# A change to a kernel

A Trainium2 kernel in Tile for eight cores. Each change is traced through the code before it is run; then its result is given, and at the end why.

## The reference

~~~python
import numpy as np
import jax
import jax.numpy as jnp
def _softmax(x, axis=-1):
    return jax.nn.softmax(x, axis=axis)
def _gelu(x):
    return jax.nn.gelu(x, approximate=True)
def _silu(x):
    return jax.nn.silu(x)
def _sigmoid(x):
    return jax.nn.sigmoid(x)
def _layernorm(x, axis=-1, eps=1e-05):
    m = jnp.mean(x, axis=axis, keepdims=True)
    v = jnp.var(x, axis=axis, keepdims=True)
    return (x - m) / jnp.sqrt(v + eps)
def _scatter_add(tgt, idx, src, axis=0):
    return tgt.at[idx].add(src)
def _segment_sum(src, seg, n):
    return jax.ops.segment_sum(src, seg, n)
kernel_name = 'mk_adj_resnorm_d1_adj_r2_4501f5'
def setup_float32(seed: int=0):
    np.random.seed(seed)
    _w = jnp.asarray
    def _rec_inputs():
        import jax
        import jax.numpy as jnp
        _gk = jax.random.key(0)
        x = -9.806e-05 + 1 * jax.random.normal(jax.random.fold_in(_gk, 1), (8192, 128), jnp.float32)
        _w = (1.0 + jnp.arange(8192, dtype=jnp.float32)) ** (-0.5)
        _w = _w / _w.mean()
        _pij = jnp.clip(0.00195312 * _w[:, None] * _w[None, :], 0.0, 1.0)
        _a = jax.random.uniform(jax.random.fold_in(_gk, 2), (8192, 8192)) < _pij
        _af = _a.astype(jnp.float32)
        adj = _af
        return (x, adj)
    x, adj = _rec_inputs()
    def _L0_gnn_setup():
        import jax, jax.numpy as jnp
        import numpy as np
        N, IN, H, C = (2048, 128, 4, 32)
        HC = H * C
        EDGE_P = 0.008
        def _linear_params(key, fan_in, fan_out, bias=True):
            k1, k2 = jax.random.split(key)
            lim = 1.0 / np.sqrt(fan_in)
            W = jax.random.uniform(k1, (fan_in, fan_out), jnp.float32, -lim, lim)
            if not bias:
                return W
            b = jax.random.uniform(k2, (fan_out,), jnp.float32, -lim, lim)
            return (W, b)
        def _transformer_conv(x, adj, Wq, bq, Wk, bk, Wv, bv, Ws, bs, Wb):
            n = x.shape[0]
            q = (x @ Wq + bq).reshape(n, H, C)
            k = (x @ Wk + bk).reshape(n, H, C)
            v = (x @ Wv + bv).reshape(n, H, C)
            attn = jnp.einsum('nhc,mhc->hnm', q, k) / np.float32(np.sqrt(C))
            mask = adj == 0.0
            neg = jnp.where(mask[None], -jnp.inf, attn)
            m = jnp.max(neg, axis=-1, keepdims=True)
            all_inf = jnp.isneginf(m)
            e = jnp.where(mask[None], 0.0, jnp.exp(neg - jnp.where(all_inf, 0.0, m)))
            denom = jnp.sum(e, axis=-1, keepdims=True)
            alpha = e / jnp.where(denom == 0.0, 1.0, denom)
            out = jnp.einsum('hnm,mhc->hnc', alpha, v)
            out = jnp.transpose(out, (1, 2, 0)).reshape(n, C * H)
            x_r = x @ Ws + bs
            beta = jax.nn.sigmoid(jnp.concatenate([out, x_r, out - x_r], axis=-1) @ Wb)
            return beta * x_r + (1.0 - beta) * out
        key = jax.random.key(0)
        ks = jax.random.split(key, 7)
        x = jax.random.normal(ks[0], (N, IN), jnp.float32)
        adj = (jax.random.uniform(ks[1], (N, N)) < EDGE_P).astype(jnp.float32)
        Wq, bq = _linear_params(ks[2], IN, HC)
        Wk, bk = _linear_params(ks[3], IN, HC)
        Wv, bv = _linear_params(ks[4], IN, HC)
        Ws, bs = _linear_params(ks[5], IN, HC)
        Wb = _linear_params(ks[6], 3 * HC, 1, bias=False)
        return dict(x=x, adj=adj, Wq=Wq, bq=bq, Wk=Wk, bk=bk, Wv=Wv, bv=bv, Ws=Ws, bs=bs, Wb=Wb)
    _L0_gnn_all = _L0_gnn_setup()
    _L0_gnn_in = {k: v for k, v in _L0_gnn_all.items() if k in ('Wq', 'bq', 'Wk', 'bk', 'Wv', 'bv', 'Ws', 'bs', 'Wb')}
    del _L0_gnn_all
    return {'x': x, 'adj': adj, 'L0_gnn_Wq': _L0_gnn_in['Wq'], 'L0_gnn_bq': _L0_gnn_in['bq'], 'L0_gnn_Wk': _L0_gnn_in['Wk'], 'L0_gnn_bk': _L0_gnn_in['bk'], 'L0_gnn_Wv': _L0_gnn_in['Wv'], 'L0_gnn_bv': _L0_gnn_in['bv'], 'L0_gnn_Ws': _L0_gnn_in['Ws'], 'L0_gnn_bs': _L0_gnn_in['bs'], 'L0_gnn_Wb': _L0_gnn_in['Wb']}
def reference_float32(x, adj, L0_gnn_Wq, L0_gnn_bq, L0_gnn_Wk, L0_gnn_bk, L0_gnn_Wv, L0_gnn_bv, L0_gnn_Ws, L0_gnn_bs, L0_gnn_Wb):
    import jax
    import jax.numpy as jnp
    def _L0_gnn_ref(x, adj, Wq, bq, Wk, bk, Wv, bv, Ws, bs, Wb):
        import jax, jax.numpy as jnp
        import numpy as np
        N, IN, H, C = (2048, 128, 4, 32)
        HC = H * C
        EDGE_P = 0.008
        def _linear_params(key, fan_in, fan_out, bias=True):
            k1, k2 = jax.random.split(key)
            lim = 1.0 / np.sqrt(fan_in)
            W = jax.random.uniform(k1, (fan_in, fan_out), jnp.float32, -lim, lim)
            if not bias:
                return W
            b = jax.random.uniform(k2, (fan_out,), jnp.float32, -lim, lim)
            return (W, b)
        def _transformer_conv(x, adj, Wq, bq, Wk, bk, Wv, bv, Ws, bs, Wb):
            n = x.shape[0]
            q = (x @ Wq + bq).reshape(n, H, C)
            k = (x @ Wk + bk).reshape(n, H, C)
            v = (x @ Wv + bv).reshape(n, H, C)
            attn = jnp.einsum('nhc,mhc->hnm', q, k) / np.float32(np.sqrt(C))
            mask = adj == 0.0
            neg = jnp.where(mask[None], -jnp.inf, attn)
            m = jnp.max(neg, axis=-1, keepdims=True)
            all_inf = jnp.isneginf(m)
            e = jnp.where(mask[None], 0.0, jnp.exp(neg - jnp.where(all_inf, 0.0, m)))
            denom = jnp.sum(e, axis=-1, keepdims=True)
            alpha = e / jnp.where(denom == 0.0, 1.0, denom)
            out = jnp.einsum('hnm,mhc->hnc', alpha, v)
            out = jnp.transpose(out, (1, 2, 0)).reshape(n, C * H)
            x_r = x @ Ws + bs
            beta = jax.nn.sigmoid(jnp.concatenate([out, x_r, out - x_r], axis=-1) @ Wb)
            return beta * x_r + (1.0 - beta) * out
        return _transformer_conv(x, adj, Wq, bq, Wk, bk, Wv, bv, Ws, bs, Wb)
    x = _layernorm(x + _L0_gnn_ref(x, adj, L0_gnn_Wq, L0_gnn_bq, L0_gnn_Wk, L0_gnn_bk, L0_gnn_Wv, L0_gnn_bv, L0_gnn_Ws, L0_gnn_bs, L0_gnn_Wb), axis=-1)
    return x
_drawn_inputs = setup_float32
def setup_float32(seed=0):
    import zlib
    import numpy as np
    out = dict(_drawn_inputs(seed))
    spreads = {}
    factors = {'L0_gnn_bq': 21.456, 'L0_gnn_bk': 64.0}
    for name, (base, spread) in spreads.items():
        noise = np.random.default_rng([zlib.crc32(name.encode()), seed]).standard_normal(out[name].shape)
        drawn = base * np.exp(spread * noise) if base else spread * noise
        out[name] = jnp.asarray(drawn.astype(out[name].dtype))
    for name, factor in factors.items():
        out[name] = (out[name] * factor).astype(out[name].dtype)
    return out
def setup_inputs():
    return {k: jnp.asarray(v).astype(jnp.bfloat16) for k, v in setup_float32(0).items()}
def reference(**inputs):
    out = reference_float32(**{k: v.astype(jnp.float32) for k, v in inputs.items()})
    return jax.tree.map(lambda v: v.astype(jnp.bfloat16), out)
~~~

## The kernel

This version passes the check below.

~~~python
import math
import concourse.bass as bass
import concourse.tile as tile
from concourse import mybir
BF = mybir.dt.bfloat16
F32 = mybir.dt.float32
I32 = mybir.dt.int32
ALU = mybir.AluOpType
ACT = mybir.ActivationFunctionType
AX = mybir.AxisListType
N, D, H, C = 8192, 128, 4, 32
R = N // 8
RT = 64
SCALE = 1.0 / math.sqrt(C)
SAFE = 75.0
A, B, L, M = (64, 2), (32, 1), (64, 4), (32, 2)
ROWS = [
    [[(None, 16)]] * 4,
    [[(None, 16)], [(None, 8), (A, 8)], [(A, 16)], [(B, 16)]],
    [[(None, 12), (A, 4)], [(A, 8), (B, 8)], [(B, 16)], [(L, 16)]],
    [[(None, 8), (A, 8)], [(B, 16)], [(L, 16)], [(L, 16)]],
    [[(None, 8), (A, 8)], [(B, 16)], [(L, 16)], [(M, 16)]],
    [[(None, 4), (A, 12)], [(B, 16)], [(L, 16)], [(M, 16)]],
    [[(None, 4), (A, 4), (B, 8)], [(L, 16)], [(M, 16)], [(M, 16)]],
    [[(None, 4), (A, 4), (B, 8)], [(L, 16)], [(M, 16)], [(M, 16)]],
]
PASSES = [(0, 7), (1, 6), (2, 5), (3, 4)]
def input_shard_spec():
    return {}
def kernel(tc, ins, outs):
    nc = tc.nc
    out = outs[0]
    pid = nc.partition_id()
    x, adj = ins["x"], ins["adj"]
    x_own = x[:, :].rearrange("(r c) f -> c r f", c=8)[bass.ds(pid, 1)]
    adj_own = adj[:, :].rearrange("(r c) m -> c r m", c=8)[bass.ds(pid, 1)]
    PS = bass.MemoryType.PSUM
    with tc.tile_pool(name="const", bufs=1) as cp:
        W = {}
        xoT = cp.tile([128, 1, R], BF, name="xoT")
        K = cp.tile([128, 64, 128], BF, name="K")
        xT = K[:].rearrange("p (o b) f -> p o (b f)", o=1)
        def load_x(i):
            nc.sync.dma_start_transpose(out=xT[:, :, i * 1024 : (i + 1) * 1024], in_=x[i * 1024 : (i + 1) * 1024, :])
        load_x(0)
        bvb4 = cp.tile([128, 8, 2, C], BF, name="bvb4")
        bvf = bvb4[:].rearrange("p (b h) k c -> p b (h k c)", b=4)
        bq = cp.tile([128, 1], BF, name="bq")
        for k in ("Wq", "Wk", "Wv"):
            W[k] = cp.tile([128, 128], BF, name=k)
            nc.scalar.dma_start(out=W[k][:], in_=ins["L0_gnn_" + k][:, :])
            if k == "Wq":
                nc.scalar.dma_start(out=bq[:], in_=ins["L0_gnn_bq"][:].rearrange("(p o) -> p o", o=1))
        nc.gpsimd.dma_start(
            out=bvf[:, 0, :], in_=ins["L0_gnn_bv"][:].rearrange("(o p) -> o p", o=1).broadcast_to([128, 128])
        )
        kT = cp.tile([128, N], BF, name="kT")
        qT = cp.tile([128, R], BF, name="qT")
        Q = cp.tile([128, H, R], BF, name="Q")
        nc.vector.memset(Q[:], 0.0)
        V = cp.tile([128, 64, 2, 96], BF, name="V")
        nc.gpsimd.memset(V[:, 0:16, :, 32:64], 1.0)
        iot = cp.tile([128, 128], F32, name="iot")
        nc.gpsimd.iota(iot[:], pattern=[[1, 128]], base=0, channel_multiplier=-1, allow_small_or_imprecise_dtypes=True)
        ident = cp.tile([128, 128], F32, name="ident")
        tri = cp.tile([128, 128], BF, name="tri")
        onesm = cp.tile([128, 128], BF, name="onesm")
        nc.gpsimd.tensor_copy(out=bvf[:, 1:4, :], in_=bvf[:, 0:1, :].broadcast_to([128, 3, 128]))
        nc.gpsimd.memset(V[:, 16:32, :, 32:64], 1.0)
        vals = cp.tile([128, 448], BF, name="vals")
        vals32 = cp.tile([128, 448], BF, name="vals32")
        nc.gpsimd.memset(vals32[:], 0.0)
        nc.gpsimd.memset(vals[:], 0.0)
        slots = cp.tile([128, 1, 64, 2], BF, name="slots")
        nc.gpsimd.iota(slots[:, 0], pattern=[[1, 64], [0, 2]], base=1, channel_multiplier=0, allow_small_or_imprecise_dtypes=True)
        VS = [cp.tile([128, 4, 2, 96], BF, name=f"VS{i}") for i in range(9)]
        xo = cp.tile([128, 8, 128], BF, name="xo")
        xrh = cp.tile([128, 8, 128], F32, name="xrh")
        base = cp.tile([128, 8, 128], F32, name="base")
        c23 = cp.tile([128, 8], F32, name="c23")
        w13 = cp.tile([128, 1, 128], F32, name="w13")
        mhalf = cp.tile([128, 8], F32, name="mhalf")
        vcol = {32: 0, 64: 0}
        def epilogue(nat, ts, fs, where, quick=False):
            nt = len(ts)
            sl = slice(ts[0], ts[-1] + 1, ts[1] - ts[0] if nt > 1 else 1)
            rec = fs.tile([128, nt, H], F32, name="rec")
            o = fs.tile([128, nt, C, H], F32, name="o")
            nc.vector.tensor_scalar(
                out=rec[:].rearrange("p t (a k) -> p t a k", k=2),
                in0=nat[:, :, :, 32:96].rearrange("p t a (k c) -> p t a k c", k=2)[:, :, :, :, 0],
                scalar1=1e-36, scalar2=None, op0=ALU.max,
            )
            nc.vector.reciprocal(out=rec[:], in_=rec[:])
            for k in range(2):
                nc.vector.tensor_tensor(
                    out=o[:].rearrange("p t c (a k) -> p t a c k", k=2)[:, :, :, :, k],
                    in0=nat[:, :, :, 96 * k : 96 * k + 32],
                    in1=rec[:].rearrange("p t (a k o) -> p t a k o", k=2, o=1)[:, :, :, k, :].broadcast_to([128, nt, 2, C]),
                    op=ALU.mult,
                )
            of = o[:].rearrange("p t c h -> p t (c h)")
            t1 = fs.tile([128, nt, 128], F32, name="t1")
            y = fs.tile([128, nt, 128], F32, name="y")
            lg = fs.tile([128, nt], F32, name="lg")
            for i in range(nt):
                nc.vector.scalar_tensor_tensor(
                    out=t1[:, i, :], in0=of[:, i, :], scalar=1.0, in1=w13[:, 0, :], op0=ALU.mult, op1=ALU.mult,
                    accum_out=lg[:, i : i + 1],
                )
            th = fs.tile([128, nt], F32, name="th")
            for i, t in enumerate(ts):
                nc.scalar.activation(
                    out=th[:, i : i + 1], in_=lg[:, i : i + 1], func=ACT.Tanh, scale=0.5, bias=c23[:, t : t + 1]
                )
            nc.vector.scalar_tensor_tensor(out=t1[:], in0=of, scalar=-0.5, in1=xrh[:, sl, :], op0=ALU.mult, op1=ALU.add)
            nc.vector.scalar_tensor_tensor(out=y[:], in0=of, scalar=0.5, in1=base[:, sl, :], op0=ALU.mult, op1=ALU.add)
            yield
            mv = fs.tile([128, nt, nc.vector.BN_AGGR_DIM], F32, name="mv")
            st = fs.tile([128, nt, nc.vector.BN_STATS_DIM], F32, name="st")
            rs = fs.tile([128, nt], F32, name="rs")
            for i in range(nt):
                nc.vector.scalar_tensor_tensor(
                    out=y[:, i, :], in0=t1[:, i, :], scalar=th[:, i : i + 1], in1=y[:, i, :], op0=ALU.mult, op1=ALU.add
                )
            for i in range(nt):
                nc.vector.bn_stats(out=st[:, i, :], in_=y[:, i, :])
            for i in range(nt):
                nc.vector.bn_aggr(out=mv[:, i, :], in_=st[:, i, :])
            nc.vector.tensor_scalar(out=rs[:], in0=mv[:, :, 1], scalar1=1e-5, scalar2=None, op0=ALU.add)
            nc.gpsimd.tensor_tensor(out=rs[:], in0=rs[:], in1=mhalf[:, 0:nt], op=ALU.pow)
            yield
            if not quick:
                yield
                yield
            for i, t in enumerate(ts):
                nc.vector.tensor_scalar(
                    out=where(t), in0=y[:, i, :], scalar1=mv[:, i, 0:1], scalar2=rs[:, i : i + 1],
                    op0=ALU.subtract, op1=ALU.mult,
                )
        with tc.tile_pool(name="sp", bufs=2, space=PS) as sp, tc.tile_pool(name="kb", bufs=1, space=PS) as kb, tc.tile_pool(
            name="vb", bufs=1, space=PS
        ) as vb, tc.tile_pool(name="mb", bufs=1, space=PS) as mb, tc.tile_pool(name="ap", bufs=1, space=PS) as ap, tc.tile_pool(
            name="adjp", bufs=13
        ) as jp, tc.tile_pool(name="ep", bufs=7) as ep, tc.tile_pool(name="gp", bufs=2) as gpool, tc.tile_pool(
            name="fs", bufs=1
        ) as fs:
            def col2(out, lhsT, rhs, start, stop):
                for i in range(2):
                    nc.tensor.matmul(
                        out(i), lhsT=lhsT(i), rhs=rhs(i), start=start, stop=stop, tile_position=(0, 64 * i)
                    )
            def col4(out, lhsT, rhs, start, stop):
                for i in range(4):
                    nc.tensor.matmul(
                        out(i), lhsT=lhsT(i), rhs=rhs(i), start=start, stop=stop, tile_position=(0, 32 * i)
                    )
            def values(v):
                v = v.rearrange("p b h f -> p (b h) f")
                return v.rearrange("p a (k c) -> p a k c", c=32)[:, :, 0:3:2, :]
            def own_rows(t, eng):
                eng.tensor_copy(
                    out=xoT[:, :, t * 128 : (t + 1) * 128],
                    in_=xT[:, 0, t * 1024 : (t + 1) * 1024].rearrange("p (r c) -> p c r", c=8)[:, bass.ds(pid, 1), :],
                )
            def project_q(c0, c1, eng):
                p = mb.tile([128, 512], F32, name="m")
                col2(
                    lambda c: p[64 * c : 64 * c + 64, 0 : c1 - c0], lambda c: W["Wq"][:, 64 * c : 64 * c + 64],
                    lambda c: xoT[:, 0, c0:c1], True, True,
                )
                if c0 == 0:
                    for h in range(H):
                        hs = slice(32 * h, 32 * h + 32)
                        nc.vector.tensor_scalar(
                            out=Q[hs, h, c0:c1], in0=p[hs, 0 : c1 - c0], scalar1=bq[hs], scalar2=None, op0=ALU.add
                        )
                nc.vector.tensor_scalar(out=qT[:, c0:c1], in0=p[:, 0 : c1 - c0], scalar1=bq[:], scalar2=None, op0=ALU.add)
                for h in range(H if c0 else 0):
                    eng.tensor_copy(out=Q[32 * h : 32 * h + 32, h, c0:c1], in_=qT[32 * h : 32 * h + 32, c0:c1])
            def late_consts():
                for v in VS:
                    nc.gpsimd.memset(v[:, :, :, 32:64], 1.0)
                nc.gpsimd.memset(mhalf[:], -0.5)
                W["Ws"] = cp.tile([128, 128], BF, name="Ws")
                nc.gpsimd.dma_start(out=W["Ws"][:], in_=ins["L0_gnn_Ws"][:, :])
                nc.gpsimd.dma_start(
                    out=bsb[:, 0, :], in_=ins["L0_gnn_bs"][:].rearrange("(o p) -> o p", o=1).broadcast_to([128, 128])
                )
                nc.gpsimd.dma_start(
                    out=wb[:], in_=ins["L0_gnn_Wb"][:, :].rearrange("(a f) o -> o a f", a=3).broadcast_to([128, 3, 128])
                )
            bsb = cp.tile([128, 1, 128], BF, name="bsb")
            bsh = cp.tile([128, 1, 128], F32, name="bsh")
            wb = cp.tile([128, 3, 128], BF, name="wb")
            w23 = cp.tile([128, 1, 128], F32, name="w23")
            def skip_path(i):
                if i == 0:
                    nc.gpsimd.tensor_scalar(out=bsh[:], in0=bsb[:], scalar1=0.5, scalar2=None, op0=ALU.mult)
                    nc.gpsimd.tensor_tensor(out=w13[:, 0, :], in0=wb[:, 0, :], in1=wb[:, 2, :], op=ALU.add)
                    nc.gpsimd.tensor_tensor(out=w23[:, 0, :], in0=wb[:, 1, :], in1=wb[:, 2, :], op=ALU.subtract)
                p = mb.tile([128, 2, 128], F32, name="m")
                for j in range(2):
                    t = 2 * i + j
                    col2(
                        lambda c: p[64 * c : 64 * c + 64, j, :],
                        lambda c: xoT[:, 0, t * 128 + 64 * c : t * 128 + 64 * c + 64], lambda c: W["Ws"][:], True, True,
                    )
                ts = slice(2 * i, 2 * i + 2)
                nc.vector.scalar_tensor_tensor(
                    out=xrh[:, ts, :], in0=p[:], scalar=0.5, in1=bsh[:].broadcast_to([128, 2, 128]), op0=ALU.mult, op1=ALU.add
                )
                nc.gpsimd.tensor_tensor(out=base[:, ts, :], in0=xrh[:, ts, :], in1=xo[:, ts, :], op=ALU.add)
                def sums():
                    pr = fs.tile([128, 2, 128], F32, name="t1")
                    for t in range(2 * i, 2 * i + 2):
                        nc.vector.scalar_tensor_tensor(
                            out=pr[:, 0, :], in0=xrh[:, t, :], scalar=1.0, in1=w23[:, 0, :], op0=ALU.mult, op1=ALU.mult,
                            accum_out=c23[:, t : t + 1],
                        )
                return sums
            def project(i):
                p = kb.tile([128, 512], F32, name="k")
                col2(
                    lambda c: p[64 * c : 64 * c + 64, :], lambda c: W["Wk"][:, 64 * c : 64 * c + 64],
                    lambda c: xT[:, 0, i * 512 : (i + 1) * 512], True, True,
                )
                nc.scalar.copy(out=kT[:, i * 512 : (i + 1) * 512], in_=p[:])
                p2 = vb.tile([128, 4, 128], F32, name="v")
                for j in range(4):
                    b = 4 * i + j
                    col2(
                        lambda c: p2[64 * c : 64 * c + 64, j, :],
                        lambda c: xT[:, 0, b * 128 + 64 * c : b * 128 + 64 * c + 64], lambda c: W["Wv"][:], True, True,
                    )
                nc.vector.tensor_tensor(
                    out=values(V[:, 4 * i : 4 * i + 4]), in0=p2[:].rearrange("p b (h k c) -> p (b h) k c", h=2, k=2),
                    in1=bvb4[:], op=ALU.add,
                )
                if i % 4 == 3:
                    g = i // 4
                    nc.sync.dma_start_transpose(
                        out=K[:, 16 * g : 16 * g + 16, :], in_=kT[:, g * 2048 : (g + 1) * 2048]
                    )
            def load(t, g):
                at = jp.tile([128, 16, 128], BF, name="at")
                nc.sync.dma_start_transpose(
                    out=at[:], in_=adj_own[0][t * 128 : (t + 1) * 128, g * 2048 : (g + 1) * 2048]
                )
                return at
            def pin(ins):
                tc.keep_in_program_order(ins)
            def dense_mask(at, nb):
                pin(nc.vector.tensor_scalar(
                    out=at[:, 0:nb, :], in0=at[:, 0:nb, :], scalar1=0.0, scalar2=None, op0=ALU.not_equal
                ))
            def flags(at, b0, nb):
                T = nb * 2
                fi = gpool.tile([128, 32], I32, name="fi", bufs=4)
                pin(nc.vector.tensor_reduce(
                    out=fi[:, 0:T].rearrange("p (b k) -> p b k", k=2),
                    in_=at[:, b0 : b0 + nb, :].bitcast(I32).rearrange("p b (k w) -> p b k w", k=2),
                    axis=AX.X, op=ALU.max, apply_absolute_value=True,
                ))
                f = gpool.tile([128, 32], BF, name="f", bufs=4)
                with tc.high_priority(offset=200):
                    nc.vector.tensor_scalar(out=f[:, 0:T], in0=fi[:, 0:T], scalar1=0, scalar2=None, op0=ALU.not_equal)
                return f
            def prefix(f, nb, cls, ps):
                Cs, Ww = cls
                T = nb * 2
                fw = f[:, 0:T].rearrange("p (w j k) -> p w j k", j=Ww, k=2)
                pw = ps[:, 0:T].rearrange("p (w j k) -> p w j k", j=Ww, k=2)
                col2(
                    lambda i: ps[64 * i : 64 * i + 64, 0:T], lambda i: tri[:, 64 * i : 64 * i + 64],
                    lambda i: f[:, 0:T], True, Ww == 1,
                )
                for d in range(1, Ww):
                    col2(
                        lambda i: pw[64 * i : 64 * i + 64, :, d:, :], lambda i: onesm[:, 0:64],
                        lambda i: fw[:, :, 0 : Ww - d, :], False, d == Ww - 1,
                    )
            def selectors(ps, f, nb, cls):
                Cs, Ww = cls
                T = nb * 2
                vt = vals if Cs == 64 else vals32
                c0 = vcol[Cs]
                vcol[Cs] += T
                val = vt[:, c0 : c0 + T]
                with tc.high_priority(offset=150):
                    nc.vector.tensor_tensor(out=val, in0=ps[:, 0:T], in1=f[:, 0:T], op=ALU.mult)
                    sel = gpool.tile([128, 2048], BF, name="sel", bufs=6)
                    sv = sel[:, 0 : Cs * T].rearrange("p (b c k) -> p b c k", c=Cs, k=2)
                    nc.vector.tensor_tensor(
                        out=sv, in0=slots[:, :, 0:Cs, :].broadcast_to([128, nb, Cs, 2]),
                        in1=val.rearrange("p (b o k) -> p b o k", o=1, k=2).broadcast_to([128, nb, Cs, 2]),
                        op=ALU.is_equal,
                    )
                return sv
            nvs = [0]
            def gather(cgs, ahead):
                n = len(cgs)
                kp = kb.tile([128, 512], F32, name="k")
                vp = vb.tile([128, 4, 128], F32, name="v")
                mp = mb.tile([128, 512], F32, name="m")
                for ci, (sv, sb, at, ab, gb, (Cs, Ww)) in enumerate(cgs):
                    for w in range(128 // Cs):
                        for j in range(Ww):
                            bi = w * Ww + j
                            base = ci * 256 + w * Cs * 2
                            col2(
                                lambda i: kp[64 * i : 64 * i + 64, base : base + Cs * 2],
                                lambda i: K[:, gb + bi, 64 * i : 64 * i + 64],
                                lambda i: sv[:, sb + bi].rearrange("p c k -> p (c k)"), j == 0, j == Ww - 1,
                            )
                for dst in range(2):
                    for ci, (sv, sb, at, ab, gb, (Cs, Ww)) in enumerate(cgs):
                        col = col2 if Cs == 64 else col4
                        for k in range(2):
                            c = 2 * ci + k
                            for j in range(Ww):
                                def lhs(i):
                                    return sv[:, sb + i * Ww + j, :, k]
                                if dst == 0:
                                    col(
                                        lambda i: vp[Cs * i : Cs * i + Cs, c, :], lhs,
                                        lambda i: values(V[:, gb + i * Ww + j : gb + i * Ww + j + 1])[:, :], j == 0, j == Ww - 1,
                                    )
                                else:
                                    col(
                                        lambda i: mp[Cs * i : Cs * i + Cs, c * RT : (c + 1) * RT], lhs,
                                        lambda i: at[:, ab + i * Ww + j, k * RT : (k + 1) * RT],
                                        j == 0, j == Ww - 1,
                                    )
                ahead(mp)
                ks = gpool.tile([128, 4, 128], BF, name="ks", bufs=4)
                for i in range(n):
                    W_ = 128 // cgs[i][5][0]
                    nc.scalar.copy(
                        out=ks[:, 2 * i : 2 * i + 2, :].rearrange("p k (w s) -> p w k s", w=W_),
                        in_=kp[:, 256 * i : 256 * i + 256].rearrange("p (w s k) -> p w k s", w=W_, k=2),
                    )
                vs = VS[nvs[0] % len(VS)]
                nvs[0] += 1
                vo, vi = values(vs[:, 0 : 2 * n]), vp[:, 0 : 2 * n, :].rearrange("p c (h k v) -> p (c h) k v", h=2, k=2)
                with tc.high_priority(offset=100):
                    if True:
                        nc.scalar.copy(out=vo, in_=vi)
                    else:
                        nc.vector.tensor_copy(out=vo, in_=vi)
                    msk = gpool.tile([128, 256], BF, name="msk", bufs=6)
                    nc.vector.tensor_scalar(
                        out=msk[:, 0 : n * 128], in0=mp[:, 0 : n * 128], scalar1=0.0, scalar2=None, op0=ALU.not_equal
                    )
                return ks, vs, msk
            work = []
            for pi, pair in enumerate(PASSES):
                dense, comp = [], []
                for side, t in enumerate(pair):
                    cur = {k: [] for k in (A, B, L, M)}
                    for g, segs in enumerate(ROWS[t]):
                        b0 = 0
                        for cls, nb in segs:
                            if cls is None:
                                for b in range(b0, b0 + nb, 2):
                                    dense.append((g, side, ("D", t, side, g, b)))
                            else:
                                per = 128 // cls[0] * cls[1]
                                for off in range(0, nb, per):
                                    cur[cls].append((g, b0, off, cls))
                                    if len(cur[cls]) == 2:
                                        comp.append((g, side, ("C", t, side, cur[cls])))
                                        cur[cls] = []
                            b0 += nb
                    left = [c for k in (A, B, L, M) for c in cur[k]]
                    for i in range(0, len(left), 2):
                        comp.append((max(c[0] for c in left[i : i + 2]), side, ("C", t, side, left[i : i + 2])))
                dense = [z[2] for z in sorted(dense, key=lambda z: z[:2] if pi else z[1::-1])]
                comp = [z[2] for z in sorted(comp, key=lambda z: z[0])]
                lead = 30 if pi == 0 else 1
                close = 4 if pi == 3 else 0
                merged, rest, di = dense[:lead], dense[lead : len(dense) - close], 0
                for i, c in enumerate(comp):
                    upto = min(i + 1, len(rest))
                    merged += rest[di:upto]
                    di = upto
                    merged.append(c)
                merged += rest[di:]
                for i, st in enumerate(merged):
                    work.append((pi, st, i == 0, i == len(merged) - 1))
                if close:
                    end = dense[len(dense) - close :]
                    assert all(st[2] == 1 for st in end)
                    for i, st in enumerate(end):
                        work.append((4, st, i == 0, i == close - 1))
            nW = len(work)
            at_of, sel_of = {}, {}
            seq = []
            def keys(w):
                st = work[w][1]
                return [(st[1], st[3])] if st[0] == "D" else [(st[1], c[0]) for c in st[3]]
            for w in range(nW):
                for k in keys(w):
                    if k not in seq:
                        seq.append(k)
            cols = {c: sum(2 * nb for k in seq for cls, nb in ROWS[k[0]][k[1]] if cls and cls[0] == c) for c in (32, 64)}
            assert cols[32] <= vals32.shape[1] and cols[64] <= vals.shape[1], cols
            def get_at(key):
                if key not in at_of:
                    at_of[key] = load(*key)
                return at_of[key]
            prj = [0]
            def need_blocks(w):
                hi = 0
                for v in range(min(w, nW - 1) + 1):
                    st = work[v][1]
                    hi = max(hi, st[3] * 16 + st[4] + 2 if st[0] == "D" else max(c[0] for c in st[3]) * 16 + 16)
                while prj[0] * 4 < hi:
                    project(prj[0])
                    prj[0] += 1
            need = []
            for w in range(nW):
                need.append(max([seq.index(k) for k in keys(w)] + need[-1:]))
            nf, nt_ = [0], [0]
            fl_of = {}
            def comp_segs(key):
                b0 = 0
                for cls, nb in ROWS[key[0]][key[1]]:
                    yield cls, b0, nb
                    b0 += nb
            def stage_flags(upto):
                while nf[0] < min(upto + 1, len(seq)):
                    key = seq[nf[0]]
                    nf[0] += 1
                    at = get_at(key)
                    for cls, b0, nb in comp_segs(key):
                        if cls is None:
                            dense_mask(at, nb)
                        else:
                            fl_of[key + (b0,)] = flags(at, b0, nb)
            def stage_prefix(upto, ps):
                c0 = 256
                while nt_[0] < min(upto + 1, nf[0]):
                    key = seq[nt_[0]]
                    nt_[0] += 1
                    for cls, b0, nb in comp_segs(key):
                        if cls is not None:
                            assert c0 + 2 * nb <= 512
                            prefix(fl_of[key + (b0,)], nb, cls, ps[:, c0 : c0 + 2 * nb])
                            todo.append((ps[:, c0 : c0 + 2 * nb], key + (b0,), nb, cls))
                            c0 += 2 * nb
            def stage_select():
                for ps, k, nb, cls in todo:
                    sel_of[k] = selectors(ps, fl_of[k], nb, cls)
                todo.clear()
            todo = []
            gat, ems, accs = {}, {}, {}
            def stage_gather(w, upto):
                st = work[w][1] if w < nW else "-"
                if st[0] != "C" and nt_[0] < min(upto + 1, nf[0]):
                    stage_prefix(upto, mb.tile([128, 512], F32, name="m"))
                if st[0] == "C":
                    t = st[1]
                    gat[w] = gather(
                        [
                            (sel_of[(t, g, b0)], off, at_of[(t, g)], b0 + off, g * 16 + b0 + off, cls)
                            for g, b0, off, cls in st[3]
                        ],
                        lambda mp: stage_prefix(upto, mp),
                    )
                stage_select()
            on_pool, now, free = [], 0.0, 14.0
            for w in range(nW):
                st = work[w][1]
                n = 2 if st[0] == "D" else len(st[3])
                now += 0.95 if st[0] == "D" else n / 2 * {A: 2.4, B: 1.9, L: 2.9, M: 1.5}[st[3][0][3]]
                on_pool.append(free <= now + (0.6 if st[0] == "C" else 0.3) and w < nW - 8)
                if on_pool[w]:
                    free = max(free, now) + 1.05 * n
            def stage_scores(w):
                st = work[w][1]
                t = st[1]
                ps = sp.tile([128, 1024], F32, name="s")
                e = ep.tile([128, 1024], BF, name="e")
                n = 4
                if st[0] == "D":
                    p4 = ps[:].rearrange("p (h c) -> p h c", h=H)
                    for bi in range(2):
                        b = st[3] * 16 + st[4] + bi
                        for hp in range(2):
                            col2(
                                lambda i: p4[64 * i : 64 * i + 64, 2 * hp : 2 * hp + 2, bi * 128 : (bi + 1) * 128],
                                lambda i: kT[:, b * 128 + 64 * i : b * 128 + 64 * i + 64],
                                lambda i: Q[:, 2 * hp : 2 * hp + 2, t * 128 : (t + 1) * 128], True, True,
                            )
                    m = at_of[(t, st[3])][:, st[4] : st[4] + 2, :].rearrange("p b r -> p (b r)")
                    m = m.rearrange("p (o c) -> p o c", o=1).broadcast_to([128, H, 256])
                    ev = e[:].rearrange("p (h c) -> p h c", h=H)
                else:
                    ks, vs, msk = gat[w]
                    n = 2 * len(st[3])
                    for c in range(n):
                        r0 = t * 128 + (c % 2) * RT
                        col2(
                            lambda i: ps[64 * i : 64 * i + 64, c * 256 : (c + 1) * 256].rearrange("p (h r) -> p h r", h=H),
                            lambda i: ks[:, c, 64 * i : 64 * i + 64],
                            lambda i: Q[:, :, r0 : r0 + RT], True, True,
                        )
                    m = msk[:, 0 : n * RT].rearrange("p (c o r) -> p c o r", c=n, o=1).broadcast_to([128, n, H, RT])
                    ev = e[:, 0 : n * 256].rearrange("p (c h r) -> p c h r", c=n, h=H)
                nc.scalar.activation(out=e[:, 0 : n * 256], in_=ps[:, 0 : n * 256], func=ACT.Exp, scale=SCALE)
                (nc.gpsimd if on_pool[w] else nc.vector).tensor_tensor(out=ev, in0=ev, in1=m, op=ALU.mult)
                ems[w] = ev
            def stage_av(w):
                pi, st, first, last = work[w]
                if first:
                    if pi < 4:
                        accs[pi] = ap.tile([128, 2, 256], F32, name="acc")
                    else:
                        accs[pi] = kb.tile([128, 2, 256], F32, name="k")
                acc, em, side = accs[pi], ems[w], st[2]
                if st[0] == "D":
                    segs = [(0, 128, V[:, st[3] * 16 + st[4] + bi], em[:, :, bi * 128 : (bi + 1) * 128]) for bi in range(2)]
                else:
                    vs = gat[w][1]
                    segs = [((c % 2) * RT, RT, vs[:, c], em[:, c]) for c in range(2 * len(st[3]))]
                for i, (a, n, v, r) in enumerate(segs):
                    a += side * 128
                    for hp in range(2):
                        col2(
                            lambda k: acc[64 * k : 64 * k + 64, hp, a : a + n], lambda k: v[:, hp, 32 * k : 32 * k + 64],
                            lambda k: r[:, 2 * hp + k, :], first and i == 0 and hp == 0,
                            last and i == len(segs) - 1 and hp == 1,
                        )
                return last
            def finish_pass(pi):
                sides = {3: [0], 4: [1]}.get(pi, [0, 1])
                with tc.high_priority(offset=200):
                    for t in (0, 1) if pi < 4 else ():
                        oTs[t] = fs.tile([128, 2, 128], F32, name=f"oT{t}")
                        nc.scalar.copy(out=oTs[t][:], in_=accs[pi][:, :, t * 128 : (t + 1) * 128])
                    if pi == 4:
                        nc.vector.tensor_tensor(out=oTs[1][:], in0=accs[4][:, :, 128:256], in1=oTs[1][:], op=ALU.add)
                yield
                if pi < 3:
                    yield
                if pi < 4:
                    nat = vb.tile([128, 2, 2, 128], F32, name="v")
                else:
                    nat = mb.tile([128, 2, 2, 128], F32, name="m")
                for i, t in enumerate(sides):
                    for a in range(2):
                        nc.tensor.transpose(out=nat[:, i, a, :], in_=oTs[t][:, a, :], identity=ident[:])
                natS = nat
                if pi < 3:
                    natS = fs.tile([128, 2, 2, 128], F32, name="natS")
                    nc.scalar.copy(out=natS[:], in_=nat[:])
                    yield
                ts = [PASSES[min(pi, 3)][t] for t in sides]
                yield from epilogue(natS[:, 0 : len(ts)], ts, fs, place, pi >= 3)
            oTs = {}
            def guard():
                mx = fs.tile([128, 2], F32, name="mx")
                for i in range(2):
                    p = mb.tile([128, 512], F32, name="m")
                    col2(
                        lambda c: p[64 * c : 64 * c + 64, :], lambda c: W["Wk"][:, 64 * c : 64 * c + 64],
                        lambda c: xoT[:, 0, i * 512 : (i + 1) * 512], True, True,
                    )
                    nc.vector.tensor_reduce(out=mx[:, i : i + 1], in_=p[:], axis=AX.X, op=ALU.max, apply_absolute_value=True)
                nc.vector.tensor_reduce(out=gt[:, 1:2], in_=mx[:], axis=AX.X, op=ALU.max)
                nc.vector.tensor_reduce(out=gt[:, 2:3], in_=qT[:], axis=AX.X, op=ALU.max, apply_absolute_value=True)
            def overflow():
                vm = fs.tile([128, 1], F32, name="vm")
                vm2 = fs.tile([128, 2], F32, name="vm2")
                for i, (v, n) in enumerate(((vals, 64), (vals32, 32))):
                    nc.vector.tensor_reduce(out=vm[:], in_=v[:], axis=AX.X, op=ALU.max)
                    nc.vector.tensor_scalar(out=vm2[:, i : i + 1], in0=vm[:], scalar1=float(n), scalar2=None, op0=ALU.is_gt)
                nc.vector.tensor_reduce(out=gt[:, 0:1], in_=vm2[:], axis=AX.X, op=ALU.max)
            gt = cp.tile([128, 32], BF, name="gt")
            nc.gpsimd.memset(gt[:], 0.0)
            head = cp.tile([128, 8, 128], BF, name="head")
            everyG = cp.tile([128, 8, 32], BF, name="everyG")
            def exchange(*pairs):
                with tc.collective(replica_groups=[list(range(8))], shared_outs=[d for d, _ in pairs], sems=1) as cc:
                    (recv,) = cc.sems
                    for dst, src in pairs:
                        cc.remote_dma_broadcast_einops(dst, src, remote_sem=recv, repeat="R p f -> S p R f")
                    cc.wait_inc(recv, 16 * len(pairs), acquire=[d for d, _ in pairs])
            def landing(n):
                got = [gpool.tile([128, 2048], BF, name="sel", bufs=6) for _ in range(n)]
                return [g[:, 1024 * i : 1024 * i + 1024].rearrange("p (r f) -> p r f", r=8) for g in got for i in range(2)]
            def place(t):
                return head[:, 2 * t if t < 4 else 2 * (7 - t) + 1, :]
            def store(t, ex, eng):
                eng.dma_start(
                    out=out[t * 1024 : (t + 1) * 1024, :].rearrange("(p r) f -> p r f", r=8), in_=ex
                )
            GL, LAG = 3, 5
            load_x(1)
            get_at(seq[0])
            nc.vector.memset(onesm[:], 1.0)
            nc.vector.tensor_scalar(out=ident[:], in0=iot[:], scalar1=0.0, scalar2=None, op0=ALU.is_equal)
            nc.vector.tensor_scalar(out=tri[:], in0=iot[:], scalar1=0.0, scalar2=None, op0=ALU.is_ge)
            load_x(2)
            get_at(seq[1])
            load_x(3)
            load_x(4)
            get_at(seq[2])
            for i in range(5, 8):
                load_x(i)
            for i in range(3, 8):
                get_at(seq[i])
            with tc.manual_schedule(engines={mybir.EngineType.PE}), tc.high_priority():
                own_rows(0, nc.vector)
                project_q(0, 128, nc.vector)
                need_blocks(0)
            stage_flags(0)
            live, late, lastgen = [], None, []
            with tc.manual_schedule(engines={mybir.EngineType.PE}):
                for w in range(nW + LAG):
                    if w < nW:
                        need_blocks(min(w + 1 + w // 4, w + GL + 6))
                        stage_gather(w + GL, need[min(w + GL + 2, nW - 1)])
                        stage_flags(need[min(w + GL + (3 if w < 24 else 5), nW - 1)])
                        stage_scores(w)
                    if late:
                        late()
                        late = None
                    for gen in list(live):
                        if next(gen, "end") == "end":
                            live.remove(gen)
                    if w >= LAG and stage_av(w - LAG):
                        gen = finish_pass(work[w - LAG][0])
                        next(gen)
                        live.append(gen)
                        lastgen = lastgen[-1:] + [gen]
                    for k in seq[nf[0] : nf[0] + 2]:
                        get_at(k)
                    if w == 0:
                        nc.gpsimd.memset(V[:, 32:48, :, 32:64], 1.0)
                        nc.gpsimd.memset(V[:, 48:64, :, 32:64], 1.0)
                        late_consts()
                    if w % 2 == 1 and w // 2 < 7:
                        own_rows(w // 2 + 1, nc.gpsimd)
                    if w == 14:
                        project_q(512, 1024, nc.gpsimd)
                    if w == 17:
                        project_q(128, 512, nc.gpsimd)
                    if w == 20:
                        nc.gpsimd.dma_start(out=xo[:], in_=x_own[0].rearrange("(t p) f -> p t f", p=128))
                    if w in (28, 30, 32, 34):
                        late = skip_path(w // 2 - 14)
                    if w == 37:
                        guard()
                    if w == nW - 5:
                        overflow()
                        ex6 = landing(3)
                        exchange((everyG[:], gt[:]), *[(ex6[i], head[:, i, :]) for i in range(6)])
                        for i in range(6):
                            store(i // 2 if i % 2 == 0 else 7 - i // 2, ex6[i], nc.sync)
            ex2 = landing(1)
            for i in range(2):
                for _ in lastgen[i]:
                    pass
                exchange((ex2[i], head[:, 6 + i, :]))
                store(3 + i, ex2[i], nc.scalar if i else nc.sync)
        with tc.tile_pool(name="gd", bufs=1) as gd, tc.tile_pool(name="gps", bufs=1, space=PS) as gps:
            onesf = gd.tile([128, 1], F32, name="onesf")
            nc.vector.memset(onesf[:], 1.0)
            st4 = gd.tile([128, 8], F32, name="st4")
            nc.vector.memset(st4[:], 0.0)
            thr = gd.tile([1, 8], F32, name="thr")
            nc.vector.memset(thr[:], SAFE / SCALE)
            nc.vector.memset(thr[:, 4:5], 0.5)
            mall = gd.tile([128, 3], F32, name="mall")
            nc.vector.tensor_reduce(
                out=mall[:], in_=everyG[:, :, 0:3].rearrange("p r c -> p c r"), axis=AX.X, op=ALU.max
            )
            for h in range(H):
                nc.vector.tensor_tensor(
                    out=st4[32 * h : 32 * h + 32, h : h + 1], in0=mall[32 * h : 32 * h + 32, 1:2],
                    in1=mall[32 * h : 32 * h + 32, 2:3], op=ALU.mult,
                )
            nc.vector.tensor_copy(out=st4[:, 4:5], in_=mall[:, 0:1])
            bp = gps.tile([1, 8], F32, name="bp")
            nc.tensor.matmul(bp[:], lhsT=onesf[:], rhs=st4[:], start=True, stop=True)
            good = gd.tile([1, 8], F32, name="good")
            nc.vector.tensor_tensor(out=good[:], in0=bp[:], in1=thr[:], op=ALU.is_le)
            goodi = gd.tile([1, 1], I32, name="goodi")
            with nc.allow_low_precision(reason="0 or 1"):
                nc.vector.tensor_reduce(out=goodi[:], in_=good[:], axis=AX.X, op=ALU.min)
            flag = nc.values_load(goodi[0:1, 0:1], min_val=0, max_val=1)
            with tc.If(flag < 1):
                with tc.tile_pool(name="fx", bufs=1) as fx:
                    full = fx.tile([128, 8, 128], BF, name="full")
                    exact_rows(tc, nc, adj_own, kT, qT, V, ident, epilogue, full, K[:].rearrange("p b f -> p (b f)"))
                    with tc.tile_pool(name="fy", bufs=1) as fy:
                        every = fy.tile([128, 8, 8, 128], BF, name="every")
                        exchange(*[(every[:, t], full[:, t, :]) for t in range(8)])
                        for t in range(8):
                            store(t, every[:, t], nc.sync)
def exact_rows(tc, nc, adj_own, kT, qT, V, ident, epilogue, fin, an):
    PS = bass.MemoryType.PSUM
    with tc.tile_pool(name="fb", bufs=1) as fb, tc.tile_pool(name="fbp", bufs=2, space=PS) as fp:
        nat = fb.tile([128, 8, 2, 128], F32, name="natf")
        with tc.For_i(0, 8, 1) as i:
            row = i * 128
            nc.sync.dma_start(out=an, in_=adj_own[0][bass.ds(row, 128), :])
            neg = fb.tile([128, N], BF, name="neg")
            nc.vector.tensor_scalar(out=neg[:], in0=an, scalar1=0.0, scalar2=-1e30, op0=ALU.is_equal, op1=ALU.mult)
            nc.vector.tensor_scalar(out=an, in0=an, scalar1=0.0, scalar2=None, op0=ALU.not_equal)
            qt = fb.tile([128, 128], BF, name="qt")
            nc.vector.tensor_copy(out=qt[:], in_=qT[:, bass.ds(row, 128)])
            for h in range(H):
                sm = fb.tile([128, N], F32, name="sm")
                for j in range(N // 512):
                    s = fp.tile([128, 512], F32, name="sf")
                    nc.tensor.matmul(
                        s[:], lhsT=qt[32 * h : 32 * h + 32, :], rhs=kT[32 * h : 32 * h + 32, j * 512 : (j + 1) * 512],
                        start=True, stop=True, tile_position=(32 * h, 0),
                    )
                    nc.vector.tensor_tensor(
                        out=sm[:, j * 512 : (j + 1) * 512], in0=s[:], in1=neg[:, j * 512 : (j + 1) * 512], op=ALU.add
                    )
                mx = fb.tile([128, 1], F32, name="mx")
                nc.vector.tensor_reduce(out=mx[:], in_=sm[:], axis=AX.X, op=ALU.max)
                nc.vector.tensor_scalar(out=sm[:], in0=sm[:], scalar1=mx[:], scalar2=None, op0=ALU.subtract)
                nc.scalar.activation(out=sm[:], in_=sm[:], func=ACT.Exp, scale=SCALE)
                nc.vector.tensor_tensor(out=sm[:], in0=sm[:], in1=an, op=ALU.mult)
                acc = fp.tile([128, 32], F32, name="af")
                for b in range(64):
                    tp = fp.tile([128, 128], F32, name="tp")
                    nc.tensor.transpose(out=tp[:], in_=sm[:, b * 128 : (b + 1) * 128], identity=ident[:])
                    eT = fb.tile([128, 128], BF, name="eT", bufs=2)
                    nc.scalar.copy(out=eT[:], in_=tp[:])
                    nc.tensor.matmul(
                        acc[:], lhsT=eT[:], rhs=V[:, b, h // 2, 64 * (h % 2) : 64 * (h % 2) + 32], start=b == 0, stop=b == 63
                    )
                nc.vector.tensor_copy(
                    out=nat[:, bass.ds(i, 1), h // 2, 96 * (h % 2) : 96 * (h % 2) + 32], in_=acc[:].rearrange("p (o c) -> p o c", o=1)
                )
                nc.vector.tensor_reduce(
                    out=nat[:, bass.ds(i, 1), h // 2, 32 * (h % 2) + 32 : 32 * (h % 2) + 33],
                    in_=sm[:].rearrange("p (o m) -> p o m", o=1), axis=AX.X, op=ALU.add,
                )
        for _ in epilogue(nat[:], list(range(8)), fb, lambda t: fin[:, t, :]):
            pass
~~~

## The check

Each version is built for the chip and then run in the instruction-level simulator with its race detector on. The run must end, and the outputs must be finite and agree with the reference within bounds. A version can fail by a data race, a semaphore race, a deadlock, NaN or inf, wrong values, a read of memory that it has not written, or a refusal by the build. The simulator fills memory that was never written with NaN and refuses most reads of bytes that still belong to an earlier tile. Tile gives a tile its slot at its first write; tiles of one tag take their slots in the order in which the code first writes them, while other ready work may be reordered; a deadlock over slots is found when the kernel is built.

## Change 1, to the kernel above

~~~diff
--- before.py
+++ after.py
@@ -226,6 +226,10 @@
                     lambda c: xT[:, 0, i * 512 : (i + 1) * 512], True, True,
                 )
                 nc.scalar.copy(out=kT[:, i * 512 : (i + 1) * 512], in_=p[:])
+                unprojected.append(i)
+            unprojected = []
+            def project_v():
+                i = unprojected.pop(0)
                 p2 = vb.tile([128, 4, 128], F32, name="v")
                 for j in range(4):
                     b = 4 * i + j
@@ -624,6 +628,8 @@
                         stage_gather(w + GL, need[min(w + GL + 2, nW - 1)])
                         stage_flags(need[min(w + GL + (3 if w < 24 else 5), nW - 1)])
                         stage_scores(w)
+                    if unprojected:
+                        project_v()
                     if late:
                         late()
                         late = None
~~~

### Trace

1. Hunk 1 splits `project(i)`. The `Wk` matmul into `kb` tag `k` and the copy to `kT` stay, and `i` goes on a list `unprojected`. `project_v()` pops one index and does the rest: `p2` (`vb` tag `v`), the add into `V`, and at `i % 4 == 3` the transpose of `kT` into `K`. Hunk 2 calls `project_v()` at most once per trip, after `stage_scores(w)`. No shape, tag or `bufs` changes.

2. Names. `project` appends to `unprojected`, a variable of `kernel` assigned before the first call, which is `need_blocks(0)` ahead of the loop. `i = unprojected.pop(0)` is local to `project_v`, and the lines below it, the `if i % 4 == 3` block included, use that `i`. Nothing is unbound.

3. Can the list grow faster than one pop per trip? In pass 0 the dense works sort by (side, g), so works 0 to 29 are row tile 0, blocks 2w and 2w+1. `need_blocks(v)` therefore asks for ceil((v+1)/2) projections, with v = w+1+w//4. Totals: before the loop 1; w=0 1; w=1 2; w=2 2; w=3 3; w=4 (v=6) 4; w=8 (v=11) 6; w=9 7; w=11 8; w=12 (v=16) 9; w=16 (v=21) 11; w=17 12; w=20 (v=26) 14; w=22 15; w=23 (v=29) 15. At w=24 v=31: work 30 is dense blocks 60 and 61, and work 31 is compact on (7,0), so hi=62 and the total is 16. No trip adds more than one. The index made before the loop is popped at w=0, when none is added. The list is empty after each trip, and the sixteenth V projection comes at w=24.

4. Is `V` written before it is read? `stage_av(w - LAG)` follows `project_v()` in a trip. Its first trip, w=5, reads `V` blocks 0 and 1, written at w=0. At w=29 it reads work 24, blocks 48 and 49, which are projection 12, made at w=19. Compact gathers read `V` too: work 31 is gathered at w=28, after w=24. No read precedes its write in program order, so Tile has the write to depend on.

5. `xT` is a view of `K`, so the transpose destroys inputs. Group 0 is overwritten at projection 3 (w=4), after K and V projections 0 to 3, which read columns 0 to 2047. Its other readers are `own_rows(0)` before the loop and `own_rows(1)` at w=1. Group 1 goes at w=11, and `own_rows(2)` and `(3)` are at w=3 and 5. Group 2 goes at w=17 and group 3 at w=24; the remaining `own_rows` end at w=13. All readers come first in the program, and the write-after-read edge is Tile's to make. The transposed `K` is first read by the gather at w=28.

6. Could the later place on the sync queue put a K transpose behind a load that waits for a slot? Loads of `seq[0]` to `seq[7]` are issued before the loop, with 13 slots. Up to w=24 `need` is at most 3, so nf is at most 4 and the look-ahead reaches only `seq[5]`. No new load stands in front. All these transposes share the SP stream, while the Trainium skill's corruption warning on DMA transposes concerns two different streams.

7. PE order is fixed by `manual_schedule`, so a slot cycle has to be asked about. `p2` of projection i waits for the DVE add of i-1, whose matmuls were earlier. Scores in front of it wait for the exponential two works back. That needs an `e` slot of seven, freed by `stage_av` of work w-9, whose trip is w-4. Could DVE be held in front of the add by a pinned `flags` waiting for `f` slots? Through w=24 `stage_flags` reaches only row tile 0, all dense, so only `dense_mask` runs, waiting on loads. No cycle closes.

8. `vb` has one buffer. Gather and `finish_pass` also use tag `v`, but from w=28 on, so first writes keep their order. The bank is read by DVE only after the PE writes, through tracked tile accesses. The V projection's matmuls into it are all single `start=True, stop=True` groups, so cleared bits cannot lose a partial sum of theirs. The `bvb4` copy and the memset of `V[:, 0:16]` still come earlier, and the add writes columns outside 32:64.

9. Weighing: the riskiest access is the deferred V matmul reading `xT` under the `K` alias. It is closed because the transpose moved with it, behind it in `project_v`, and the list drains every trip. No fault was found; a pass is expected.

Verdict before the run: it passes the check (chance of passing: 95 in 100).

### Result

The version passed the check.

## Why change 1 passed

A near version gave wrong values:

~~~text
AssertionError: relative error 5.252709e-02 > 2e-2
assert 0.0525270864215625 < 0.02
~~~

From that version to this one:

~~~diff
--- before.py
+++ after.py
@@ -227,9 +227,4 @@
                 )
                 nc.scalar.copy(out=kT[:, i * 512 : (i + 1) * 512], in_=p[:])
-                if i % 4 == 3:
-                    g = i // 4
-                    nc.sync.dma_start_transpose(
-                        out=K[:, 16 * g : 16 * g + 16, :], in_=kT[:, g * 2048 : (g + 1) * 2048]
-                    )
                 unprojected.append(i)
             unprojected = []
@@ -247,4 +242,9 @@
                     in1=bvb4[:], op=ALU.add,
                 )
+                if i % 4 == 3:
+                    g = i // 4
+                    nc.sync.dma_start_transpose(
+                        out=K[:, 16 * g : 16 * g + 16, :], in_=kT[:, g * 2048 : (g + 1) * 2048]
+                    )
             def load(t, g):
                 at = jp.tile([128, 16, 128], BF, name="at")
~~~

`xT = K[:].rearrange("p (o b) f -> p o (b f)", o=1)` makes `K` and the transposed input one buffer. The transpose of group g into `K[:, 16 * g : 16 * g + 16, :]` erases columns 2048g to 2048g+2047 of `xT`, so it must come after every reader of them. The deferred V projection is the last such reader in the fourth projection of a group.

The passing version keeps `if i % 4 == 3:` inside `project_v`, behind the matmuls that read `xT`. The list drains every trip, so when index 3, 7, 11 or 15 comes up, the earlier V projections of its group are done.

The near version leaves that block in `project`, ahead of `unprojected.append(i)`. The V matmuls of those four indices then take transposed keys for x: blocks 12 to 15, 28 to 31, 44 to 47 and 60 to 63, which is 16 of 64. Tile orders the accesses as the program writes them, so no race appears, and the bytes are written and finite. Only the comparison objects: `relative error 5.252709e-02 > 2e-2`. The message names no buffer, but the moved block is the only difference. The rule, overwrite an alias only after its last read, comes from the code.

On a chip. No chip run of this version is shown, and a pass in the simulator leaves that open.

The trace in hindsight. The forecast was right, and step 5 decided it, with the drain count of step 3. Two steps hold false words.

Step 6: "Up to w=24 `need` is at most 3, so nf is at most 4". At w=24 `stage_flags` takes `need[32]`, which is 4 because work 31 uses key (7,0); nf becomes 5, and the look-ahead reaches `seq[6]`, not only `seq[5]`. Those loads are still among the eight issued before the loop, so its conclusion stands.

Step 7: "Through w=24 `stage_flags` reaches only row tile 0, all dense". At w=24 it reaches (7,0) and calls `flags` twice, before `project_v`. Those are the first two of four `f` slots, so nothing waits.

The pass settles the slot-cycle doubt for the build.

To carry over. When a deferred computation reads a buffer that shares its bytes with a later product, check that the overwrite is deferred behind the last reader too, and that the deferral queue is drained of the earlier readers by then.
